# A change to a kernel

A Trainium2 kernel in raw Bass. Each change is traced through the code before it is run; then its result is given, and at the end why.

## The inputs

From the reference program:

~~~python
kernel_name = 'mk_sandwich_d1_jaxref_r8_5f4898'
~~~

The reference program's inputs, by name, type and shape:

~~~text
L0_attn_hidden_states: float32 [8, 256, 256]
L0_attn_in_proj_w: float32 [10304, 256]
L0_attn_conv_w: float32 [6144, 4]
L0_attn_conv_b: float32 [6144]
L0_attn_dt_bias: float32 [64]
L0_attn_A_log: float32 [64]
L0_attn_D: float32 [64]
L0_attn_norm_w: float32 [4096]
L0_attn_out_proj_w: float32 [256, 4096]
L0_ffn_gate_w: float32 [8, 256]
L0_ffn_expert_fc1: float32 [8, 176, 256]
L0_ffn_expert_fc2: float32 [8, 176, 256]
L0_ffn_expert_proj: float32 [8, 256, 176]
L0_ffn_shared_fc1: float32 [704, 256]
L0_ffn_shared_fc2: float32 [704, 256]
L0_ffn_shared_proj: float32 [256, 704]
L0_ffn_shared_gate_w: float32 [1, 256]
~~~

## The kernel

This version passes the check below. Parts that the changes do not touch are left out, as marked.

~~~python
import concourse.bass as bass
from concourse import mybir
from contextlib import ExitStack
def mamba_moe_sandwich_kernel(nc, x_d, wx_d, wz_d, wo_d, par_d, wdt_d, dtb_d, alog_d,
                              wf_d, wg_d, sq_const_d, mask_d, tie_d, l_const_d, r_const_d, f_hot_d, out_d):
    fp32, f32r, bf16 = mybir.dt.float32, mybir.dt.float32r, mybir.dt.bfloat16
    ALU = mybir.AluOpType
    ACT = mybir.ActivationFunctionType
    AX = mybir.AxisListType
    NBATCH, SEQ, HID = 8, 256, 256
    TOK = NBATCH * SEQ
    TILES = TOK // 128
    KH = HID // 128
    GROUPS, HPG, P = 8, 8, 64
    HEADS = GROUPS * HPG
    CT = HPG * P // 128
    CONVT = CT + 2
    TAPS = 4
    PAIRS = NBATCH // 2
    UT = 2 * SEQ
# ... lines 21 to 24 left out
    INTER = HEADS * P
# ... lines 26 to 28 left out
    CHUNKS = TOK // UT
# ... lines 30 to 34 left out
    BLK = 3
    BORDER = (0, 2, 1)
    outer = ExitStack()
    with outer:
        def sem(name):
            return outer.enter_context(nc.semaphore(name))
        def need(eng, s, value):
            if isinstance(value, int) and value <= 0:
                return
            eng.wait_ge(s, value)
        cs_parts = nc.dram_tensor("cs_parts", (GROUPS, LROWS, NBATCH * BLK * 128), bf16, kind="Internal").ap()
        def make_sb(stack):
            return lambda name, shape, dt: stack.enter_context(nc.sbuf_tensor(name, shape, dt))
        sb = make_sb(outer)
        PS = outer.enter_context(nc.psum_tensor("PS", [128, 8, 512], fp32))
        xnT_hi = sb("xnT_hi", [128, KH, TOK], f32r)
        xnT_lo = sb("xnT_lo", [128, KH, TOK], f32r)
        outT = sb("outT", [128, KH, TOK], fp32)
# ... lines 53 to 58 stand in the diff
        wraw = sb("wraw", [128, KH * CONVT * 128], fp32)
        praw = sb("praw", [128, NPAR], fp32)
        wx_hi = sb("wx_hi", [128, KH, CONVT * 128], f32r)
        wx_lo = sb("wx_lo", [128, KH, CONVT * 128], f32r)
        wz_hi = sb("wz_hi", [128, KH, CT * 128], f32r)
        wz_lo = sb("wz_lo", [128, KH, CT * 128], f32r)
        wo_hi = sb("wo_hi", [128, CT, HID], f32r)
        wo_lo = sb("wo_lo", [128, CT, HID], f32r)
        par_a = sb("par_a", [128, PA], fp32)
        xT = sb("xT", [128, 2, CT, UT], fp32)
        BC = sb("BC", [128, 2, 2, UT], fp32)
        acc = sb("acc", [128, 3, UT], fp32)
        mask = sb("mask", [128, BLK * 128], fp32)
        L = sb("L", [DROWS, 2, 2, BLK * 128], bf16)
# ... lines 73 to 77 left out
        sb = make_sb(s0)
# ... lines 79 to 86 left out
        st = sb("st", [128, TILES, 6], fp32)
# ... lines 88 to 121 left out
        s_ms = sem("s0_memset")
        s_dtT = sem("s0_dt_copied")
        s_dtt = sem("s0_dt_turned")
        QT = TILES // 4
        a_done, z_done, t_done, cb_done = sem("a_done"), sem("z_done"), sem("t_done"), sem("cb_done")
        d_done, yt_done, o_done = sem("decay_done"), sem("yT_done"), sem("proj_done")
        t0_done, xs_done, zs_done = sem("tap3_done"), sem("conv_silu_done"), sem("z_silu_done")
        exp_done = sem("exp_done")
        sq_done, hi_done = sem("y_squared"), sem("g_hi_done")
        wx_hi_done, wz_hi_done, wo_hi_done, wo_scaled = sem("wx_hi_done"), sem("wz_hi_done"), sem("wo_hi_done"), sem("wo_scaled")
        cbm_done, conv_done, tap_link, m_done = sem("cb_masked"), sem("conv_done"), sem("tap_link"), sem("m_done")
        y_done, xdt_done, oacc_done = sem("y_done"), sem("xdt_done"), sem("proj_added")
        pa_done, pd_done = sem("conv_params_ready"), sem("skip_params_ready")
        ssq_link, gy_done, lo_done = sem("squares_added"), sem("gated_done"), sem("g_lo_done")
# ... lines 136 to 141 stand in the diff
        PD = PS[:, 2:4, :]
        def load_lr(sp, g, q, b, bt):
            need(sp, d_done, BLK * (bt - 2) + BLK)
            n = 2 * q + b
            src = cs_parts[g, :, BLK * 128 * n:BLK * 128 * n + BLK * 128]
            sp.dma_start(L[0:LROWS, b, :, :], src.unsqueeze(1).to_broadcast([LROWS, 2, BLK * 128])).then_inc(l_in[b], 16)
            rows = src.rearrange("(p h) t -> p h t", h=HPG)
            for c in range(2):
                for s in range(2):
                    t = 256 * c + 64 * s
                    sp.dma_start(R[LROWS:SUMS, b, c, s, :, :], rows[:, :, t:t + 64]).then_inc(r_in[b], 16)
        def in_proj(pe, bank, whi, wlo, c0, q, s):
            n = 0
            for lhs, rhs in ((whi, xnT_hi), (whi, xnT_lo), (wlo, xnT_hi)):
                for k in range(KH):
                    mm = pe.matmul(PS[:, bank, :], lhs[:, k, c0:c0 + 128], rhs[:, k, UT * q:UT * q + UT],
                                   start=(n == 0), stop=(n == 3 * KH - 1))
                    n += 1
            mm.then_inc(s, 1)
# ... lines 161 to 164 left out
        def tap3(act, g, v, k):
# ... lines 166 to 169 left out
            act.activation(acc[:, k % 3, :], PS[:, XBANK[k], :], ACT.Identity,
                           scale=par_a[:, TAPS * k + TAPS - 1:TAPS * k + TAPS],
                           bias=par_a[:, TAPS * CONVT + k:TAPS * CONVT + k + 1]).then_inc(t0_done, 1)
# ... lines 173 to 181 left out
        def split_x_hi(act, g, k):
            act.wait_ge(s_raw, 48 * g + 16)
            need(act, a_done, CONVT * PAIRS * g - CONVT + k + 1)
            act.activation(wx_hi[:, :, 128 * k:128 * k + 128], wraw_x[:, :, 128 * k:128 * k + 128],
                           ACT.Copy).then_inc(wx_hi_done, 1)
        def split_z_hi(act, g, ct):
            act.wait_ge(s_raw, 48 * g + 32)
            need(act, z_done, CT * PAIRS * g - CT + ct + 1)
            act.activation(wz_hi[:, :, 128 * ct:128 * ct + 128], wraw_z[:, :, 128 * ct:128 * ct + 128],
                           ACT.Copy).then_inc(wz_hi_done, 1)
# ... lines 192 to 219 left out
        with nc.Block() as block:
            @block.sync
            def _(sp):
                for i in range(4):
                    sp.dma_start(x_v[:, QT * i:QT * i + QT, :], xd_v[:, QT * i:QT * i + QT, :]).then_inc(s_x0[i], 16)
                for dst, src in ((ident, sq_const_d[:, 0:128]), (umask, sq_const_d[:, 128:256]),
                                 (sufmask, sq_const_d[:, 256:384]), (mask, mask_d), (dtb, dtb_d),
                                 (alog, alog_d), (l_const, l_const_d), (r_const, r_const_d)):
                    sp.dma_start(dst[:, :], src).then_inc(s_c0, 16)
                sp.dma_start(wdt_raw[:, :, :], wdt_d.rearrange("p (k n) -> p k n", k=KH)).then_inc(s_c0, 16)
                sp.dma_start(praw[:, :], par_d[0, :, :]).then_inc(s_par, 16)
                sp.dma_start(wraw[:, :], wx_d[0, :, :]).then_inc(s_raw, 16)
                sp.wait_ge(wx_lo_done, CONVT)
                sp.dma_start(wraw[:, 0:KH * CT * 128], wz_d[0, :, :]).then_inc(s_raw, 16)
                for i in range(PARTS):
                    sp.wait_ge(s_p, i + 1)
                    for hf in range(2):
# ... lines 237 to 248 stand in the diff
                    pool.tensor_copy(L[:, b, :, :], l_const[:, :].rearrange("p (s n) -> p s n", s=2)).then_inc(s_ms, 1)
                    for c in range(2):
                        pool.tensor_copy(R[:, b, c, :, :, :].rearrange("p s h i -> p s (h i)"),
                                         r_const[:, :].unsqueeze(1).to_broadcast([DROWS, 2, HPG * 64])).then_inc(s_ms, 1)
# ... lines 253 to 259 left out
                pool.memset(outT[:, :, :], 0.0).then_inc(s_ms, 1)
            @block.vector
            def _(dve):
                def stats(i):
                    a, b = QT * i, QT * i + QT
                    dve.wait_ge(s_x0[i], 16)
                    for t in range(a, b):
                        ins = dve.bn_stats(st[:, t, :], x_v[:, t, :])
                    ins.then_inc(s_stat, 1)
                    dve.wait_ge(s_stat, 2 * i + 1)
                    for t in range(a, b):
                        ins = dve.bn_aggr(mv[:, t, :], st[:, t, :])
                    ins.then_inc(s_stat, 1)
                def normalise(i):
# ... lines 274 to 277 left out
                    for t in range(a, b):
                        ins = dve.tensor_scalar(xn[:, t, :], x_v[:, t, :], mv[:, t, 0:1], rstd[:, t:t + 1],
                                                ALU.subtract, ALU.mult)
                    ins.then_inc(s_xn, 1)
# ... lines 282 to 334 left out
            def _(act):
                act.wait_ge(s_ms, 1)
                for i in range(4):
                    act.wait_ge(s_stat, 2 * i + 2)
                    act.activation(std[:, QT * i:QT * i + QT], mv[:, QT * i:QT * i + QT, 1], ACT.Sqrt,
                                   bias=epsc[:, 0:1]).then_inc(s_sqrt, 1)
# ... lines 341 to 384 left out
            def _(pe):
                pe.wait_ge(s_c0, 16 * 9)
                for i in range(4):
                    pe.wait_ge(s_xn, i + 1)
                    for k in range(KH):
                        for t in range(QT):
                            mm = pe.transpose(PS[:, KH * i + k, 128 * t:128 * t + 128],
# ... lines 392 to 394 left out
                for i in range(4):
                    pe.wait_ge(s_lo0, max(KH * i + 2, i + 3))
                    n = 0
                    for lhs, rhs in ((wdt_hi, xnT_hi), (wdt_lo, xnT_hi), (wdt_hi, xnT_lo)):
                        for k in range(KH):
                            mm = pe.matmul(PS[0:HEADS, 2 + i, :], lhs[:, k, :], rhs[:, k, 512 * i:512 * i + 512],
# ... lines 401 to 422 left out
        sb = make_sb(mamba)
# ... lines 424 to 438 left out
        with nc.Block() as block:
# ... lines 440 to 463 left out
            def _(pe):
# ... lines 465 to 479 left out
                def decay(u, b, bt, n):
# ... lines 481 to 485 left out
                    for s in range(2):
                        mm = pe.matmul(PS[:, 2 + s, :], L[:, b, s, 128 * blk:128 * blk + 128],
                                       R[:, b, min(blk, 1), s, :, :], start=True, stop=True)
                    mm.then_inc(d_done, 1)
                def turn_x(u, up, b, bt, c):
# ... lines 491 to 494 left out
                    for ct in range(CT):
                        mm = pe.transpose(PT[:, 128 * ct:128 * ct + 128], xT[:, up, ct, t:t + 128], ident[:, :])
                    mm.then_inc(t_done, 1)
                def y_t(par, bt, half):
# ... lines 499 to 502 left out
                    for cc in range(2):
                        ct = 2 * half + cc
                        for c in range(2):
                            for s in range(2):
# ... lines 507 to 510 left out
                                mm = pe.matmul(o, lhs, rhs, start=(c == 0), stop=(c == 1))
                    mm.then_inc(yt_done, 1)
                def project(g, u, m):
                    if m == 0:
                        pe.wait_ge(lo_done, 4 * u + 4)
                        pe.wait_ge(wo_lo_done, CT * g + CT)
                        pe.wait_ge(cbm_done, min(2 * u + 4, 2 * PAIRS * GROUPS) if isinstance(u, int) else 2 * u + 4)
                    else:
                        pe.wait_ge(oacc_done, KH * u + m)
                    for ct in range(CT):
                        for n, (lhs, rhs) in enumerate(((wo_hi, g_hi), (wo_hi, g_lo), (wo_lo, g_hi))):
                            mm = pe.matmul(PO, lhs[:, ct, 128 * m:128 * m + 128], rhs[:, ct, :],
                                           start=(ct == 0 and n == 0), stop=(ct == CT - 1 and n == 2))
                    mm.then_inc(o_done, 1)
# ... lines 525 to 574 left out
                            c_by_b(v, 1 - up, 0, 2 * v)
                c_by_b(0, 0, 0, 0)
                decay(0, 0, 0, 0)
                groups(pe, body)
# ... lines 579 to 584 stand in the diff
            def _(act):
                def z_silu(u, ct):
                    act.wait_ge(z_done, CT * u + ct + 1)
                    need(act, gy_done, 4 * u - 1 + ct // 2)
                    act.activation(sz[:, ct, :], PS[:, ZBANK[ct], :], ACT.Silu).then_inc(zs_done, 1)
                def decay_exp(par, bt, n):
                    act.wait_ge(d_done, BLK * bt + n + 1)
                    need(act, yt_done, 2 * bt - 2)
                    act.activation(M[:, par, BORDER[n], :, :].rearrange("p h (s i) -> p s h i", s=2),
                                   PD.rearrange("p s (h i) -> p s h i", i=64), ACT.Exp).then_inc(exp_done, 1)
                def square(bt, half):
                    n = 2 * bt + half
                    act.wait_ge(y_done, n + 1)
                    need(act, ssq_link, 2 * n - 2)
                    act.activation(y2[:, half, :, :], y[:, half, :, :], ACT.Square).then_inc(sq_done, 1)
                def gated_hi(u, b, bt, half):
                    n = 2 * bt + half
                    act.wait_ge(gy_done, n + 1)
                    need(act, o_done, KH * u)
                    act.activation(g_hi[:, 2 * half:2 * half + 2, SEQ * b:SEQ * b + SEQ], gy[:, half, :, :],
                                   ACT.Copy).then_inc(hi_done, 1)
                def split_o(g, ct):
                    act.wait_ge(wo_scaled, CT * g + ct + 1)
                    need(act, o_done, KH * PAIRS * g)
                    act.activation(wo_hi[:, ct, :], wraw_o[:, ct, :], ACT.Copy).then_inc(wo_hi_done, 1)
                def body(g, last):
                    for q in range(PAIRS):
# ... lines 612 to 666 left out
                        gated_hi(u, 0, bt - 1, 0)
# ... lines 668 to 674 left out
                            for k in range(3, CONVT):
                                split_x_hi(act, g + 1, k)
                        z_silu(u, 3)
                groups(act, body)
# ... lines 679 to 687 stand in the diff
                    dve.wait_ge(cb_done, bt + 1)
                    need(dve, m_done, BLK * bt)
                    dve.tensor_tensor(cbm[:, :], PO[:, 0:BLK * 128], mask[:, :], ALU.mult).then_inc(cbm_done, 1)
                def decay_cb(par, bt, n):
                    if n == 0:
                        dve.wait_ge(cbm_done, bt + 1)
                    dve.wait_ge(exp_done, BLK * bt + n + 1)
                    blk = BORDER[n]
                    dve.scalar_tensor_tensor(M[:, par, blk, :, :], M[:, par, blk, :, :], 1.0,
                                             cbm[:, 128 * blk:128 * blk + 128].unsqueeze(1).to_broadcast([128, HPG, 128]),
                                             ALU.min, ALU.mult).then_inc(m_done, 1)
                def add_skip(g, up, b, bt, half):
# ... lines 700 to 704 left out
                    for cc in range(2):
                        ct = 2 * half + cc
                        ins = dve.scalar_tensor_tensor(y[:, half, cc, :], xT[:, up, ct, SEQ * b:SEQ * b + SEQ],
                                                       par_d_sb[:, ct:ct + 1], PY[:, cc, :], ALU.mult, ALU.add)
                    ins.then_inc(y_done, 1)
# ... lines 710 to 716 left out
                def add_proj(q, u, m):
                    dve.wait_ge(o_done, KH * u + m + 1)
                    o = outT[:, m, UT * q:UT * q + UT]
                    dve.tensor_tensor(o, PO, o, ALU.add).then_inc(oacc_done, 1)
# ... lines 721 to 794 left out
                end = 2 * PAIRS * GROUPS
# ... lines 796 to 801 left out
            def _(pool):
                def gate(u, b, bt, half):
                    n = 2 * bt + half
                    pool.wait_ge(y_done, n + 1)
                    pool.wait_ge(zs_done, CT * u + 2 * half + 2)
                    need(pool, hi_done, n - 1)
                    need(pool, lo_done, n - 1)
                    pool.tensor_tensor(gy[:, half, :, :], y[:, half, :, :],
                                       sz[:, 2 * half:2 * half + 2, SEQ * b:SEQ * b + SEQ], ALU.mult).then_inc(gy_done, 1)
                def gated_lo(b, bt, half):
                    cts, ts = slice(2 * half, 2 * half + 2), slice(SEQ * b, SEQ * b + SEQ)
                    pool.wait_ge(hi_done, 2 * bt + half + 1)
                    pool.tensor_tensor(g_lo[:, cts, ts], gy[:, half, :, :], g_hi[:, cts, ts].bitcast(fp32),
                                       ALU.subtract).then_inc(lo_done, 1)
                def add_squares(q, b, bt, half):
                    n = 2 * bt + half
                    pool.wait_ge(sq_done, n + 1)
                    tok = ssq[:, UT * q + SEQ * b:UT * q + SEQ * b + SEQ]
                    for cc in range(2):
                        need(pool, ssq_link, 2 * n + cc)
                        pool.tensor_tensor(tok, tok, y2[:, half, cc, :], ALU.add).then_inc(ssq_link, 1)
# ... lines 823 to 834 left out
                def body(g, last):
                    for q in range(PAIRS):
# ... lines 837 to 860 left out
                        gate(u, 0, bt, 0)
                        gated_lo(0, bt, 0)
                        if q == 0:
                            split_o(g, (0, 1))
                        add_squares(q, 0, bt, 0)
                        if q == 2 and not last:
                            for k in range(3, CONVT):
                                split_x_lo(pool, g + 1, k)
                        gate(u, 0, bt, 1)
# ... lines 870 to 880 stand in the diff
        END = CHUNKS * FT
        EARLY = CHUNKS * AHEAD
        PSTEPS = [(c, f) for c in range(CHUNKS) for f in range(AHEAD)]
        BUF = (1, 0, 2)
        x1 = sb("x1", [128, TILES, HID], fp32)
        xo = sb("xo", [128, TILES, HID], fp32)
        wf_raw = sb("wf_raw", [128, 2, 768], fp32)
        wf_hi = sb("wf_hi", [128, AHEAD, 768], f32r)
        wf_lo = sb("wf_lo", [128, AHEAD, 768], f32r)
# ... lines 890 to 896 stand in the diff
        st = [sb(f"st_{i}", [128, TILES, 6], fp32) for i in range(2)]
        mv = [sb(f"mv_{i}", [128, TILES, 2], fp32) for i in range(2)]
        std = [sb(f"std_{i}", [128, TILES], fp32) for i in range(2)]
        rstd = [sb(f"rstd_{i}", [128, TILES], fp32) for i in range(2)]
        scl = sb("scl", [128, TILES], fp32)
        shf = [sb(f"shf_{i}", [128, TILES], fp32) for i in range(2)]
        NLG = ROUTES + 1
        wg_raw = sb("wg_raw", [128, KH, NLG], fp32)
        wg_hi = sb("wg_hi", [128, KH, NLG], f32r)
# ... lines 906 to 919 left out
        sl = sb("sl", [128, 2, UT], fp32)
        hm = sb("hm", [128, 2 + EARLY, UT], fp32)
        hc = sb("hc", [128, 2, UT], fp32)
        h_hi = sb("h_hi", [128, CHUNKS, UT], f32r)
# ... lines 924 to 931 stand in the diff
        s_gh, s_gl, s_lg, s_lc, s_lt = sem("s2_gate_w_hi"), sem("s2_gate_w_lo"), sem("s2_logits"), sem("s2_logits_copied"), sem("s2_logits_turned")
        s_link, s_q, s_e, s_cp = sem("s2_dve_link"), sem("s2_shifted_logits"), sem("s2_exp"), sem("s2_route_parts")
        s_ct, s_cc = sem("s2_combT"), sem("s2_combT_copied")
        f1_done, f2_done, g_done, p_done = sem("fc1_done"), sem("fc2_done"), sem("route_weight_done"), sem("moe_proj_done")
        sl_done, hhi_done, wfh_done = sem("fc1_silu_done"), sem("h_hi_done"), sem("moe_w_hi_done")
        hm_done, hc_done, fa_done = sem("h_done"), sem("h_scaled"), sem("moe_proj_added")
# ... lines 938 to 942 left out
        def pair_loop(eng, body):
            body(AHEAD, 1, 1, BUF[AHEAD - 1], False)
            body(AHEAD + 1, 2, 0, 1, False)
            with eng.Fori(1, (FT - AHEAD) // 2 - 1) as i:
                body(2 * i + AHEAD, i + 1, 1, 0, False)
# ... lines 948 to 957 stand in the diff
                for f in range(2):
                    sp.dma_start(wf_raw[:, f, :], wf_d[f, :, :]).then_inc(s_f[f], 16)
                sp.dma_start(x1[:, :, :], xd_v).then_inc(s_in[0], 16)
                for dst, src in ((wg_raw[:, :, :], wg_d.rearrange("p (k n) -> p k n", k=KH)),
                                 (tie[:, :], tie_d), (hot_raw[:, :], f_hot_d)):
                    sp.dma_start(dst, src).then_inc(s_in[1], 16)
                def reload(f, par):
                    sp.wait_ge(wfl_done, f + 1)
                    sp.dma_start(wf_raw[:, par, :], wf_d[f + 2, :, :]).then_inc(s_f[par], 16)
                for f in range(AHEAD):
                    reload(f, f % 2)
                def body(f, filled, par, before, last):
                    if not last:
                        reload(f, par)
                pair_loop(sp, body)
                for i in range(CHUNKS):
                    sp.wait_ge(s_o4, i + 1)
                    sp.dma_start(out_v[:, quarter(i), :], xo[:, quarter(i), :]).then_inc(s_out, 16)
# ... lines 976 to 988 stand in the diff
                    for k in range(KH):
                        for t in range(QT):
                            mm = pe.transpose(PS[:, 2 + k, 128 * t:128 * t + 128],
                                              xo[:, QT * i + t, 128 * k:128 * k + 128], ident[:, :])
# ... lines 993 to 998 stand in the diff
                            for k in range(KH):
                                w0 = 256 * k + 128 * which
                                mm = pe.matmul(PS[:, 4 + 2 * which + j_parity(j, c), :], whl[:, par, w0:w0 + 128],
                                               xhl[:, k, UT * c:UT * c + UT],
                                               start=(n == 0), stop=(n == 3 * KH - 1))
                                n += 1
                        mm.then_inc(f2_done if which else f1_done, 1)
                def j_parity(j, c):
                    return j % 2 if isinstance(j, int) else c % 2
# ... lines 1008 to 1012 left out
                def logits(i):
                    pe.wait_ge(s_gl, 1)
                    pe.wait_ge(s_l2, KH * i + KH if i < 2 else KH * CHUNKS)
                    n = 0
                    for lhs, rhs in ((wg_hi, xnT_hi), (wg_lo, xnT_hi), (wg_hi, xnT_lo)):
                        for k in range(KH):
                            mm = pe.matmul(PS[0:NLG, i, :], lhs[:, k, :], rhs[:, k, UT * i:UT * i + UT],
                                           start=(n == 0), stop=(n == 3 * KH - 1))
                            n += 1
                    mm.then_inc(s_lg, 1)
                def route_weight(f, c):
                    hot = f_hot[:, 128 * f:128 * f + 128] if isinstance(f, int) else f_hot[:, bass.ds(128 * f, 128)]
# ... lines 1025 to 1035 stand in the diff
                    pe.wait_ge(fa_done, END - CHUNKS + i + 1)
                    if i < 2:
                        pe.wait_ge(hm_done, END)
                    else:
                        pe.wait_ge(hc_done, END)
                    for t in range(QT):
                        for k in range(KH):
# ... lines 1043 to 1062 stand in the diff
                logits(1)
                early(2)
                logits(2)
                early(3)
# ... lines 1067 to 1069 left out
                pe.wait_ge(s_lc, CHUNKS)
                for t in range(TILES):
                    mm = pe.transpose(PS[:, 0, NLG * t:NLG * t + NLG], lgT[:, 128 * t:128 * t + 128], ident[0:NLG, 0:NLG])
                mm.then_inc(s_lt, 1)
# ... lines 1074 to 1076 left out
                cps = PS[0:CROWS, 2:4, :].bitcast(bf16).rearrange("p b t -> p (b t)")
                for t in range(TILES):
                    mm = pe.transpose(cps[:, 128 * t:128 * t + 128],
                                      cparts[:, t, :, :].rearrange("p a r -> p (a r)"), ident_b[:, :])
                mm.then_inc(s_ct, 1)
                early(9)
                pe.wait_ge(s_cc, 1)
                route_weight(0, 0)
                route_weight(0, 1)
# ... lines 1086 to 1094 stand in the diff
                        j = CHUNKS * f + c
                        pe.wait_ge(hc_done, j - 1)
                        hidden(j, par, c)
                        route_weight(f, c)
                        project(j - 2, par if c >= 2 else before, (c - 2) % CHUNKS)
                pair_loop(pe, body)
                project(END - 2, 0, CHUNKS - 2)
                turn_sum(0)
                project(END - 1, 0, CHUNKS - 1)
                for i in range(1, CHUNKS):
                    turn_sum(i)
            @block.scalar
            def _(act):
                def split(f, filled, par, buf):
                    act.wait_ge(s_f[par], 16 * (filled + 1))
                    if isinstance(f, int) and f < AHEAD + 2:
                        need(act, p_done, CHUNKS * (f - 2))
                    else:
                        act.wait_ge(p_done, CHUNKS * (f - 1))
                    act.activation(wf_hi[:, buf, :], wf_raw[:, par, :], ACT.Copy).then_inc(wfh_done, 1)
                def row_std(i):
                    act.wait_ge(s_v2, i + 1)
                    act.activation(std[0][:, quarter(i)], v2[:, quarter(i)], ACT.Sqrt, bias=epsc[:, 0:1]).then_inc(s_sd, 1)
                def scaled(i):
# ... lines 1119 to 1125 stand in the diff
                    act.activation(std[1][:, quarter(i)], mv[1][:, quarter(i), 1], ACT.Sqrt, bias=epsc[:, 0:1]).then_inc(s_sd2, 1)
                def normed(i):
                    act.wait_ge(s_f2, i + 1)
                    for t in range(QT):
                        n = QT * i + t
                        act.activation(xo[:, n, :], x1[:, n, :], ACT.Identity, scale=rstd[1][:, n:n + 1],
                                       bias=shf[1][:, n:n + 1]).then_inc(s_n, 1)
                def high_x(i):
                    for k in range(KH):
                        act.wait_ge(s_t2, KH * i + k + 1)
                        act.activation(xnT_hi[:, k, UT * i:UT * i + UT], PS[:, 2 + k, :], ACT.Copy).then_inc(s_h2, 1)
                def silu(j, par):
                    act.wait_ge(f1_done, j + 1)
                    need(act, hm_done, j - 1)
                    act.activation(sl[:, par, :], PS[:, 4 + par, :], ACT.Silu).then_inc(sl_done, 1)
                def copy_logits(i):
                    act.wait_ge(s_lg, i + 1)
                    act.activation(lgT[:, UT * i:UT * i + UT], PS[0:NLG, i, :], ACT.Copy).then_inc(s_lc, 1)
                def high(j, c):
# ... lines 1145 to 1176 stand in the diff
                copy_logits(0)
                copy_logits(1)
                silu(2, 0)
                copy_logits(2)
# ... lines 1181 to 1186 left out
                act.activation(sm[:, :], lg[:, :, E], ACT.Exp, scale=-1.0).then_inc(s_e, 1)
# ... lines 1188 to 1203 left out
                for i in range(CHUNKS):
                    act.wait_ge(s_ag4, 2 * i + 2)
                    act.activation(std[0][:, quarter(i)], mv[0][:, quarter(i), 1], ACT.Sqrt, bias=epsc[:, 0:1]).then_inc(s_sd4, 1)
                    act.wait_ge(s_f4, i + 1)
                    for t in range(QT):
                        n = QT * i + t
                        act.activation(xo[:, n, :], rows_ps(BANK4[i], t), ACT.Identity, scale=rstd[0][:, n:n + 1],
                                       bias=shf[0][:, n:n + 1]).then_inc(s_sc4, 1)
            @block.vector
            def _(dve):
                links = [0]
                def linked(ins):
                    links[0] += 1
                    ins.then_inc(s_link, 1)
                    dve.wait_ge(s_link, links[0])
# ... lines 1219 to 1225 stand in the diff
                    linked(ins)
                    dve.tensor_tensor(v2[:, quarter(i)], rn2[:, quarter(i)], mv[0][:, quarter(i), 1], ALU.mult).then_inc(s_v2, 1)
                def scales(i):
                    q = quarter(i)
                    dve.wait_ge(s_sd, i + 1)
                    linked(dve.reciprocal(rstd[0][:, q], std[0][:, q]))
                    linked(dve.tensor_tensor(scl[:, q], rstd[0][:, q], rn[:, q], ALU.mult))
                    dve.scalar_tensor_tensor(shf[0][:, q], mv[0][:, q, 0], -1.0, scl[:, q], ALU.mult, ALU.mult).then_inc(s_f1, 1)
                def stats2(i):
                    dve.wait_ge(s_x1, i + 1)
                    for t in range(QT):
                        ins = dve.bn_stats(st[1][:, QT * i + t, :], x1[:, QT * i + t, :])
                    ins.then_inc(s_ag2, 1)
                    dve.wait_ge(s_ag2, 2 * i + 1)
                    for t in range(QT):
                        ins = dve.bn_aggr(mv[1][:, QT * i + t, :], st[1][:, QT * i + t, :])
                    ins.then_inc(s_ag2, 1)
                def scales2(i):
                    q = quarter(i)
                    dve.wait_ge(s_sd2, i + 1)
                    linked(dve.reciprocal(rstd[1][:, q], std[1][:, q]))
                    dve.scalar_tensor_tensor(shf[1][:, q], mv[1][:, q, 0], -1.0, rstd[1][:, q], ALU.mult, ALU.mult).then_inc(s_f2, 1)
                def low_x(i):
                    for k in range(KH):
                        dve.wait_ge(s_h2, KH * i + k + 1)
                        dve.tensor_tensor(xnT_lo[:, k, UT * i:UT * i + UT], PS[:, 2 + k, :],
                                          xnT_hi[:, k, UT * i:UT * i + UT].bitcast(fp32), ALU.subtract).then_inc(s_l2, 1)
                def gated(j, par, slot):
                    dve.wait_ge(sl_done, j + 1)
                    dve.wait_ge(f2_done, j + 1)
                    dve.tensor_tensor(hm[:, slot, :], PS[:, 6 + par, :], sl[:, par, :], ALU.mult).then_inc(hm_done, 1)
                def early(p):
                    c, f = PSTEPS[p]
                    gated(p, p % 2, 2 + CHUNKS * f + c)
                def routed(j, par, slot):
                    dve.wait_ge(g_done, j + 1)
                    need(dve, hlo_done, j - 1)
                    dve.tensor_tensor(hc[:, par, :], PS[:, par, :], hm[:, slot, :], ALU.mult).then_inc(hc_done, 1)
# ... lines 1264 to 1295 stand in the diff
                    early(p)
                early(4)
                dve.wait_ge(s_lt, 1)
                linked(dve.tensor_copy(lg[:, :, :], PS[:, 0, 0:TILES * NLG].rearrange("p (t r) -> p t r", t=TILES)))
# ... lines 1300 to 1305 left out
                dve.tensor_reduce(mx[:, :], pr[:, :, :], AX.X, ALU.add)
# ... lines 1307 to 1332 left out
                dve.tensor_copy(combT[:, :], PS[0:CROWS, 2:4, :].bitcast(bf16).rearrange("p b t -> p (b t)")).then_inc(s_cc, 1)
                early(9)
                for j in range(EARLY):
                    dve.wait_ge(hm_done, j + 1)
# ... lines 1337 to 1343 left out
                def body(f, filled, par, before, last):
                    for c in range(CHUNKS):
                        j = CHUNKS * f + c
                        gated(j, c % 2, c % 2)
                        dve.wait_ge(hm_done, j + 1)
# ... lines 1349 to 1352 left out
                def stats4(i):
                    dve.wait_ge(s_tr4, i + 1)
                    for t in range(QT):
                        ins = dve.bn_stats(st[0][:, QT * i + t, :], rows_ps(BANK4[i], t))
                    ins.then_inc(s_ag4, 1)
                    dve.wait_ge(s_ag4, 2 * i + 1)
                    for t in range(QT):
                        ins = dve.bn_aggr(mv[0][:, QT * i + t, :], st[0][:, QT * i + t, :])
                    ins.then_inc(s_ag4, 1)
# ... lines 1362 to 1366 left out
                def residual(i):
                    dve.wait_ge(s_sc4, QT * i + QT)
                    dve.tensor_tensor(xo[:, quarter(i), :], xo[:, quarter(i), :], x1[:, quarter(i), :], ALU.add).then_inc(s_o4, 1)
# ... lines 1370 to 1380 left out
                residual(2)
                residual(3)
            @block.gpsimd
            def _(pool):
                def split(f, buf, par):
                    pool.wait_ge(wfh_done, f + 1)
                    pool.tensor_tensor(wf_lo[:, buf, :], wf_raw[:, par, :], wf_hi[:, buf, :].bitcast(fp32),
                                       ALU.subtract).then_inc(wfl_done, 1)
                def residual(i):
                    need(pool, s_xo, QT * i + QT)
                    pool.tensor_tensor(x1[:, quarter(i), :], x1[:, quarter(i), :], xo[:, quarter(i), :], ALU.add).then_inc(s_x1, 1)
                def low(j, c):
# ... lines 1393 to 1407 stand in the diff
                    low(j, j % CHUNKS)
                    if j == 7:
                        split(AHEAD, 1, 1)
                def body(f, filled, par, before, last):
                    for c in range(CHUNKS):
                        low(CHUNKS * f + c, c)
                        if c == 2 and not (isinstance(f, int) and f == FT - 1):
                            split(f + 1, 1 - par, 1 - par)
                pair_loop(pool, body)
def kernel(L0_attn_hidden_states, L0_attn_in_proj_w, L0_attn_conv_w, L0_attn_conv_b, L0_attn_dt_bias,
# ... lines 1418 to 1424 left out
    G, CT, HID, INTER, GN, H = 8, 4, 256, 4096, 1024, 64
# ... lines 1426 to 1440 left out
    par = np.concatenate([tiles(by_group(bcx(cw), 4), CT + 2), tiles(by_group(bcx(cb)), CT + 2),
# ... lines 1442 to 1456 left out
    after = one(np.arange(128)[None, None, :] > 64 * np.arange(2)[None, :, None] + np.arange(64)[:, None, None])
    after = np.stack([after, 0 * after, after], axis=2)
# ... lines 1459 to 1464 left out
    ins = dict(x=x, wx=k_major(by_group(bcx(np.concatenate([wx, wB, wC])), HID)), wz=k_major(wz.reshape(G, -1, HID)),
# ... lines 1466 to 1478 left out
~~~

## The check

Each version is built for the chip and then run in the instruction-level simulator with its race detector on. The run must end, and the outputs must be finite and agree with the reference within bounds. A version can fail by a data race, a semaphore race, a deadlock, NaN or inf, wrong values, a read of memory that it has not written, or a refusal by the build. The simulator fills memory that was never written with NaN and refuses most reads of bytes that still belong to an earlier tile. The race detector takes semaphore waits and drains, with what follows from them, as order. Queue order serves between TensorE's matmuls and transposes, except in the row-tile case below; on another engine it does not order a compute instruction's write after an earlier compute instruction's read, whatever the distance. It also counts as data races, when nothing orders them, two engines on one PSUM bank and 32-partition quadrant, reads included; two matmuls from different row tiles of one tiling mode into one bank and quadrant; and two Pool instructions in which different Q7 cores both read or both write the same 16 partitions, the cores being counted from each operand's start partition. A wait on an engine's compute instruction covers its earlier compute instructions. Most reads of SBUF or PSUM bytes last written under another tensor's name are refused, padding included.

## Change 1, to the kernel above

~~~diff
--- before.py
+++ after.py
@@ -53,6 +53,7 @@
         ident = sb("ident", [128, 128], fp32)
         ssq = sb("ssq", [128, TOK], fp32)
         epsc = sb("epsc", [128, 1], fp32)
+        ones = sb("ones", [128, 1], fp32)
         mamba = ExitStack()
         sb = make_sb(mamba)
         dt_sb = sb("dt_sb", [128, TILES, GROUPS, HPG], fp32)
@@ -136,6 +137,20 @@
         wx_lo_done, wz_lo_done, wo_lo_done = sem("wx_lo_done"), sem("wz_lo_done"), sem("wo_lo_done")
         l_in = [sem(f"l_in{b}") for b in range(2)]
         r_in = [sem(f"r_in{b}") for b in range(2)]
+        s_var, s_tr = sem("s2_var_psum"), sem("s2_outT_turned")
+        BANK1 = (0, 2, 4, 0)
+        def rows_ps(bank, i):
+            return PS[:, bank + i // 2, HID * (i % 2):HID * (i % 2) + HID]
+        def turn_out(pe, i):
+            for t in range(QT):
+                for k in range(KH):
+                    mm = pe.transpose(rows_ps(BANK1[i], t)[:, 128 * k:128 * k + 128],
+                                      outT[:, k, UT * i + 128 * t:UT * i + 128 * t + 128], ident[:, :])
+            mm.then_inc(s_tr, 1)
+        def sum_squares(pe, i):
+            for t in range(QT * i, QT * i + QT):
+                mm = pe.matmul(PS[:, 7, t:t + 1], ssq[:, 128 * t:128 * t + 128], ones[:, :], start=True, stop=True)
+            mm.then_inc(s_var, 1)
         PT = PS[:, 4, :]
         PO = PS[:, 6, :]
         PY = PS[:, 5, :].rearrange("p (c t) -> p c t", c=2)
@@ -237,12 +252,13 @@
                         sp.dma_start(cs_parts[:, HPG * i:HPG * i + HPG, CSN * hf:CSN * hf + CSN],
                                      csp[i][HEADS * hf:HEADS * hf + HEADS, :]).then_inc(s_scr, 16)
                 sp.wait_ge(s_scr, 16 * PARTS * 2)
-                sp.wait_ge(s_ms, 8)
+                sp.wait_ge(s_ms, 9)
                 load_lr(sp, 0, 0, 0, 0)
                 load_lr(sp, 0, 0, 1, 1)
             @block.gpsimd
             def _(pool):
                 pool.memset(epsc[:, :], EPS).then_inc(s_ms, 1)
+                pool.memset(ones[:, :], 1.0).then_inc(s_ms, 1)
                 pool.memset(ssq[:, :], 0.0).then_inc(s_ms, 1)
                 pool.wait_ge(s_c0, 16 * 9)
                 def constant_rows(b):
@@ -579,6 +595,14 @@
                 end = 2 * PAIRS * GROUPS
                 y_t(1, end - 1, 0)
                 y_t(1, end - 1, 1)
+                pe.wait_ge(zs_done, CT * PAIRS * GROUPS)
+                pe.wait_ge(exp_done, BLK * end)
+                for i in range(2):
+                    pe.wait_ge(oacc_done, KH * (PAIRS * (GROUPS - 1) + i + 1))
+                    turn_out(pe, i)
+                for i in range(3):
+                    pe.wait_ge(ssq_link, 8 * (PAIRS * (GROUPS - 1) + i + 1))
+                    sum_squares(pe, i)
                 project(GROUPS - 1, PAIRS * GROUPS - 1, 0)
                 project(GROUPS - 1, PAIRS * GROUPS - 1, 1)
             @block.scalar
@@ -679,9 +703,10 @@
                 end = 2 * PAIRS * GROUPS
                 gated_hi(PAIRS * GROUPS - 1, 0, end - 2, 1)
                 square(end - 2, 1)
-                for half in range(2):
-                    gated_hi(PAIRS * GROUPS - 1, 1, end - 1, half)
-                    square(end - 1, half)
+                gated_hi(PAIRS * GROUPS - 1, 1, end - 1, 0)
+                gated_hi(PAIRS * GROUPS - 1, 1, end - 1, 1)
+                square(end - 1, 0)
+                square(end - 1, 1)
             @block.vector
             def _(dve):
                 def mask_cb(bt):
@@ -870,11 +895,13 @@
                 groups(pool, body)
                 u, q = PAIRS * GROUPS - 1, PAIRS - 1
                 gated_lo(0, 2 * u, 1)
+                gate(u, 1, 2 * u + 1, 0)
+                gated_lo(1, 2 * u + 1, 0)
+                gate(u, 1, 2 * u + 1, 1)
+                gated_lo(1, 2 * u + 1, 1)
                 add_squares(q, 0, 2 * u, 1)
-                for half in range(2):
-                    gate(u, 1, 2 * u + 1, half)
-                    gated_lo(1, 2 * u + 1, half)
-                    add_squares(q, 1, 2 * u + 1, half)
+                add_squares(q, 1, 2 * u + 1, 0)
+                add_squares(q, 1, 2 * u + 1, 1)
         mamba.close()
         sb = make_sb(outer)
         AHEAD = 3
@@ -890,7 +917,6 @@
         combT = sb("combT", [CROWS, TOK], bf16)
         f_hot = sb("f_hot", [CROWS, FT * 128], bf16)
         hot_raw = sb("hot_raw", [CROWS, FT * 128], fp32)
-        ones = sb("ones", [128, 1], fp32)
         rn = sb("rn", [128, TILES], fp32)
         rn2 = sb("rn2", [128, TILES], fp32)
         v2 = sb("v2", [128, TILES], fp32)
@@ -924,8 +950,8 @@
         h_lo = sb("h_lo", [128, CHUNKS, UT], f32r)
         s_in = [sem(f"s2_in{i}") for i in range(2)]
         s_f = [sem(f"moe_weights_in{i}") for i in range(2)]
-        s_on, s_var, s_rn = sem("s2_ones"), sem("s2_var_psum"), sem("s2_std")
-        s_tr, s_ag, s_v2, s_sd = sem("s2_outT_turned"), sem("s2_stats"), sem("s2_variance"), sem("s2_row_std")
+        s_rn = sem("s2_std")
+        s_ag, s_v2, s_sd = sem("s2_stats"), sem("s2_variance"), sem("s2_row_std")
         s_f1, s_xo, s_x1 = sem("s2_scales"), sem("s2_scaled"), sem("s2_residual")
         s_ag2, s_sd2, s_f2, s_n = sem("s2_stats2"), sem("s2_row_std2"), sem("s2_scales2"), sem("s2_normed")
         s_t2, s_h2, s_l2, s_z = sem("s2_xT"), sem("s2_hi"), sem("s2_lo"), sem("s2_outT_zeroed")
@@ -948,10 +974,10 @@
                 body(2 * i + AHEAD + 1, i + 2, 0, 1, False)
             body(FT - 2, FT // 2 - 1, 1, 0, True)
             body(FT - 1, FT // 2, 0, 1, True)
+        def sum_bank(j):
+            return 6 if isinstance(j, int) and 3 <= j < EARLY - 2 and j % 2 else 2
         def quarter(i):
             return slice(QT * i, QT * i + QT)
-        def rows_ps(bank, i):
-            return PS[:, bank + i // 2, HID * (i % 2):HID * (i % 2) + HID]
         with nc.Block() as block:
             @block.sync
             def _(sp):
@@ -976,13 +1002,6 @@
                 sp.wait_ge(s_out, 16 * CHUNKS)
             @block.tensor
             def _(pe):
-                def turn_out(i):
-                    need(pe, s_xo, QT * i)
-                    for t in range(QT):
-                        for k in range(KH):
-                            mm = pe.transpose(rows_ps(0, t)[:, 128 * k:128 * k + 128],
-                                              outT[:, k, UT * i + 128 * t:UT * i + 128 * t + 128], ident[:, :])
-                    mm.then_inc(s_tr, 1)
                 def turn_normed(i):
                     pe.wait_ge(s_n, QT * i + QT)
                     need(pe, s_l2, KH * i)
@@ -993,6 +1012,8 @@
                         mm.then_inc(s_t2, 1)
                 def hidden(j, par, c):
                     need(pe, hm_done, j - 1)
+                    if isinstance(j, int) and j == 0:
+                        pe.wait_ge(s_rn, 1)
                     for which in range(2):
                         n = 0
                         for whl, xhl in ((wf_hi, xnT_hi), (wf_hi, xnT_lo), (wf_lo, xnT_hi)):
@@ -1025,11 +1046,16 @@
                     pe.matmul(PS[:, c % 2, :], hot, combT[:, UT * c:UT * c + UT], start=True, stop=True).then_inc(g_done, 1)
                 def project(j, par, c):
                     pe.wait_ge(hlo_done, j + 1)
-                    need(pe, fa_done, j)
+                    bank = sum_bank(j)
+                    if isinstance(j, int) and 3 <= j < EARLY - 2:
+                        pe.wait_ge(fa_done, j - 1)
+                        pe.wait_ge(hm_done, EARLY)
+                    else:
+                        need(pe, fa_done, j)
                     for m in range(KH):
                         w0 = 512 + 128 * m
                         for n, (whl, hhl) in enumerate(((wf_hi, h_hi), (wf_hi, h_lo), (wf_lo, h_hi))):
-                            mm = pe.matmul(PS[:, 2 + m, :], whl[:, par, w0:w0 + 128], hhl[:, c, :],
+                            mm = pe.matmul(PS[:, bank + m, :], whl[:, par, w0:w0 + 128], hhl[:, c, :],
                                            start=(n == 0), stop=(n == 2))
                     mm.then_inc(p_done, 1)
                 def turn_sum(i):
@@ -1043,20 +1069,17 @@
                             mm = pe.transpose(rows_ps(BANK4[i], t)[:, 128 * k:128 * k + 128],
                                               outT[:, k, UT * i + 128 * t:UT * i + 128 * t + 128], ident[:, :])
                     mm.then_inc(s_tr4, 1)
-                pe.wait_ge(s_on, 1)
-                for t in range(TILES):
-                    mm = pe.matmul(PS[:, 4, t:t + 1], ssq[:, 128 * t:128 * t + 128], ones[:, :], start=True, stop=True)
-                mm.then_inc(s_var, 1)
-                turn_out(0)
-                turn_out(1)
+                sum_squares(pe, CHUNKS - 1)
+                turn_out(pe, 2)
+                pe.wait_ge(s_xo, QT)
+                turn_out(pe, 3)
+                pe.wait_ge(s_xo, 2 * QT)
                 turn_normed(0)
-                turn_out(2)
-                pe.wait_ge(s_rn, 1)
+                turn_normed(1)
+                pe.wait_ge(s_xo, 3 * QT)
                 early(0)
-                turn_normed(1)
-                turn_out(3)
+                turn_normed(2)
                 early(1)
-                turn_normed(2)
                 turn_normed(3)
                 pe.wait_ge(s_xo, TILES)
                 logits(0)
@@ -1086,9 +1109,10 @@
                 for j in range(2, EARLY):
                     if 8 + j < EARLY:
                         early(8 + j)
-                    project(j - 2, BUF[(j - 2) // CHUNKS], (j - 2) % CHUNKS)
                     pe.wait_ge(hc_done, j - 1)
                     route_weight(j // CHUNKS, j % CHUNKS)
+                    project(j - 2, BUF[(j - 2) // CHUNKS], (j - 2) % CHUNKS)
+                pe.wait_ge(fa_done, EARLY - 2)
                 def body(f, filled, par, before, last):
                     pe.wait_ge(wfl_done, f + 1)
                     for c in range(CHUNKS):
@@ -1119,7 +1143,7 @@
                     act.wait_ge(s_f1, i + 1)
                     for t in range(QT):
                         n = QT * i + t
-                        act.activation(xo[:, n, :], rows_ps(0, t), ACT.Identity, scale=scl[:, n:n + 1],
+                        act.activation(xo[:, n, :], rows_ps(BANK1[i], t), ACT.Identity, scale=scl[:, n:n + 1],
                                        bias=shf[0][:, n:n + 1]).then_inc(s_xo, 1)
                 def row_std2(i):
                     act.wait_ge(s_ag2, 2 * i + 2)
@@ -1145,32 +1169,32 @@
                     act.wait_ge(hc_done, j + 1)
                     need(act, p_done, j - 3)
                     act.activation(h_hi[:, c, :], hc[:, c % 2, :], ACT.Copy).then_inc(hhi_done, 1)
-                act.wait_ge(s_var, 1)
-                act.activation(rn[:, :], PS[:, 4, 0:TILES], ACT.Sqrt, scale=1.0 / INTER, bias=epsc[:, 0:1]).then_inc(s_rn, 1)
+                act.wait_ge(s_var, CHUNKS)
+                act.activation(rn[:, :], PS[:, 7, 0:TILES], ACT.Sqrt, scale=1.0 / INTER, bias=epsc[:, 0:1]).then_inc(s_rn, 1)
+                row_std(0)
+                row_std(1)
+                scaled(0)
+                row_std(2)
+                scaled(1)
                 split(0, 0, 0, BUF[0])
-                row_std(0)
-                scaled(0)
-                split(1, 0, 1, BUF[1])
-                row_std(1)
-                scaled(1)
                 row_std2(0)
+                scaled(2)
                 normed(0)
-                row_std(2)
-                scaled(2)
+                row_std(3)
                 high_x(0)
+                scaled(3)
                 row_std2(1)
                 normed(1)
-                split(2, 1, 0, BUF[2])
-                row_std(3)
-                scaled(3)
+                split(1, 0, 1, BUF[1])
                 high_x(1)
                 row_std2(2)
                 normed(2)
-                act.wait_ge(s_in[1], 16 * 3)
-                act.activation(wg_hi[:, :, :], wg_raw[:, :, :], ACT.Copy).then_inc(s_gh, 1)
+                split(2, 1, 0, BUF[2])
                 high_x(2)
                 row_std2(3)
                 normed(3)
+                act.wait_ge(s_in[1], 16 * 3)
+                act.activation(wg_hi[:, :, :], wg_raw[:, :, :], ACT.Copy).then_inc(s_gh, 1)
                 high_x(3)
                 silu(0, 0)
                 silu(1, 1)
@@ -1219,7 +1243,7 @@
                 def stats(i):
                     dve.wait_ge(s_tr, i + 1)
                     for t in range(QT):
-                        ins = dve.bn_stats(st[0][:, QT * i + t, :], rows_ps(0, t))
+                        ins = dve.bn_stats(st[0][:, QT * i + t, :], rows_ps(BANK1[i], t))
                     linked(ins)
                     for t in range(QT):
                         ins = dve.bn_aggr(mv[0][:, QT * i + t, :], st[0][:, QT * i + t, :])
@@ -1264,32 +1288,33 @@
                 def add_up(j, c):
                     dve.wait_ge(p_done, j + 1)
                     o = outT[:, :, UT * c:UT * c + UT]
-                    dve.tensor_tensor(o, PS[:, 2:4, :], o, ALU.add).then_inc(fa_done, 1)
+                    bank = sum_bank(j)
+                    dve.tensor_tensor(o, PS[:, bank:bank + KH, :], o, ALU.add).then_inc(fa_done, 1)
                 dve.tensor_copy(ident_b[:, :], ident[:, :])
                 dve.wait_ge(s_rn, 1)
                 linked(dve.reciprocal(rn[:, :], rn[:, :]))
                 linked(dve.tensor_tensor(rn2[:, :], rn[:, :], rn[:, :], ALU.mult))
                 stats(0)
+                stats(1)
                 scales(0)
-                stats(1)
+                stats(2)
+                scales(1)
                 stats2(0)
-                scales(1)
+                scales(2)
                 scales2(0)
-                stats(2)
+                stats(3)
                 stats2(1)
-                scales(2)
+                scales(3)
+                low_x(0)
                 scales2(1)
-                low_x(0)
-                stats(3)
                 stats2(2)
-                scales(3)
+                low_x(1)
                 scales2(2)
-                low_x(1)
                 stats2(3)
+                low_x(2)
+                scales2(3)
                 dve.wait_ge(s_gh, 1)
                 dve.tensor_tensor(wg_lo[:, :, :], wg_raw[:, :, :], wg_hi[:, :, :].bitcast(fp32), ALU.subtract).then_inc(s_gl, 1)
-                scales2(3)
-                low_x(2)
                 dve.tensor_copy(f_hot[:, :], hot_raw[:, :])
                 low_x(3)
                 for p in range(4):
@@ -1393,15 +1418,14 @@
                     pool.wait_ge(hhi_done, j + 1)
                     pool.tensor_tensor(h_lo[:, c, :], hc[:, c % 2, :], h_hi[:, c, :].bitcast(fp32),
                                        ALU.subtract).then_inc(hlo_done, 1)
-                pool.memset(ones[:, :], 1.0).then_inc(s_on, 1)
-                split(0, BUF[0], 0)
                 pool.wait_ge(s_in[0], 16)
                 residual(0)
+                residual(1)
+                split(0, BUF[0], 0)
+                residual(2)
                 split(1, BUF[1], 1)
-                residual(1)
-                residual(2)
+                residual(3)
                 split(2, BUF[2], 0)
-                residual(3)
                 pool.wait_ge(s_tr, CHUNKS)
                 pool.memset(outT[:, :, :], 0.0).then_inc(s_z, 1)
                 for j in range(EARLY):
~~~

### Trace

1. The hunks in order.
- `ones` moves to the outer stack, `[128,1]` fp32, allocated before the mamba stack.
- `s_var`, `s_tr`, `BANK1 = (0, 2, 4, 0)`, `rows_ps`, `turn_out`, `sum_squares` (bank 7, columns 0 to 15) are made early.
- `s_ms` wait goes from 8 to 9, and a Pool memset of `ones` is added as the second increment.
- The PE tail of the mamba block gets two waits, `turn_out` 0 and 1 (banks 0-1, 2-3) and `sum_squares` 0..2 before the last `project`.
- The act tail and the Pool tail are reordered.
- `sum_bank` picks bank 2 or 6; `project` and `add_up` use it.
- The last block's PE, act, dve and Pool orders change; `s_on` goes away; the variance moves from bank 4 to bank 7.

2. `s_ms`. Increments: epsc 1, ones 2, ssq 3, then per b one L copy and two R copies, 3 each, total 9 for two b's. Formerly 2+6=8, now 3+6=9, so `sp.wait_ge(s_ms, 9)` fits. The act wait `s_ms >= 1` covers epsc, still first. The outT memset comes last and was 9, now 10. A left-out wait on 9 for outT cannot be seen.

3. PE tail, PSUM banks. `turn_out(pe, 0)` writes banks 0-1, `turn_out(pe, 1)` banks 2-3. Who read those last? Banks 2-3 are `PD`, read by `decay_exp`; `pe.wait_ge(exp_done, BLK * end)` is the total count of 3·64=192, so those reads have ended. Banks 0, 1 and 7 belong to XBANK/ZBANK, whose values are left out. `pe.wait_ge(zs_done, CT * PAIRS * GROUPS)` = 128 covers all z reads, and as act runs in queue order, that wait covers act's earlier instructions, tap3 included. DVE reads of x banks (the conv taps) must precede `conv_done`, which the silu and hence y depend on; y_t's last inputs depend on them as well. Bank 7: c_by_b writes PO, bank 6, so 7 is an XBANK or ZBANK and is covered likewise.

4. Does any of these waits block for ever? The last `zs_done` is z_silu(u,3) in the last group's body, which needs `gy_done` 4u-1+1 = 4u, met by earlier gates. `exp_done` 192 needs all decays, which are issued before y_t(end-1). `oacc_done` for i=0: 2·(28+1)=58, i=1: 60. Total before the last project: u=0..30 are done, 62. Projects for u=30 precede in PE order, so 58 and 60 hold once DVE adds. `ssq_link` per pair q: 2 batches × 2 halves × 2 cc = 8. For i=0,1,2: 8·29=232, 240, 248. The last `ssq_link` total is 256. Pool's squares for u ≤ 30 are before the tail; bt = 2·30+1 = 61 gives n=123 and count 248 after it. If add_squares of u=30, half 1 is delayed into body u=31, it still precedes that tail and needs `sq_done` and the `ssq_link` of Pool's own earlier adds, not the last project. The act side: square(end-2,1) etc. follow, with `ssq_link` need.

5. The act tail against the Pool tail. Act: gated_hi(0,e-2,1), square(e-2,1), gated_hi(e-1,0), gated_hi(e-1,1), square(e-1,0), square(e-1,1). Pool: gated_lo(0,62,1), gate(63,0), gated_lo, gate(63,1), gated_lo, add_squares(62,1), add_squares(63,0), add_squares(63,1).
Gate(63,0) has n=126: y_done 127, hi_done ≥125, lo_done ≥125. gate(63,1) needs hi ≥126, lo ≥126. lo is 126 after gated_lo(62,1), which is n=125. All earlier.
square(62,1): n=125, needs ssq_link ≥248. Pool reaches 248 after n=123, before the tail; n=124 is done in the body too, as the tail's first add is n=125. So 250 holds at tail entry.
square(63,0): n=126 needs ssq_link ≥250, met. square(63,1): n=127 needs 252, after add_squares n=125, which needs sq_done 126, given by square(62,1). Good.
DVE: add_skip writes y[half] and its guards are in left-out lines. y(63,0) overwrites y(62,0), read by square(62,0) and gate(62,0). y(63,1) overwrites y(62,1), read by square(62,1), issued before in act. If add_skip waits on `sq_done`, these counts remain in n order. gated_hi(63,1) before square(63,0) needs gy_done 128, which needs gate(63,1), y_done 128, hence y_t(63,1): PE issues it before its new waits. No dependence on square(63,0) unless add_skip(63,1) waited sq_done 127; its slot y[1] needs only count n-1, i.e. 126, given. Closed as far as the printed lines show.

6. The last project waits lo_done 4·31+4=128, reached before squares now. PE's sum_squares(2) waits ssq_link 248, no cycle.

7. `sum_squares` orders. ssq columns for chunk i: 128·t for t in 4i..4i+3 equals UT·i.. so q=i. Value read after 8·(28+i+1), all groups' q=i adds done. For q=2, u=30: 248. Pool's in-place adds are complete at that count. Bank 7 with start=True and stop=True per column: clearing bits is harmless, since every column is written once. Old bank data unaffected.

8. `turn_out` reads outT for chunk i after oacc_done 58 and 60: add_proj for u=28+i, both m, so complete. Its operands are fp32 with `ident`, as before.

9. Block end. The final block begins after the Block's exit, which orders engines as it did. sum_squares(3) then runs with all ssq final; the ssq tail is in Pool of the previous block. turn_out(2) writes banks 4-5: `PT` and `PY` reads were in the previous block. turn_out(3) writes banks 0-1 after s_xo ≥ QT=4: scaled(0) has 4 increments, so act has read them. DVE's stats(0) reads banks 0-1: scaled(0) waits s_f1 1, after scales(0), which waits s_sd ≥1 from s_v2 1 after stats(0). Ordered. Then `s_xo` 8 before turn_normed(0) on banks 2-3: scaled(1) read them; stats(1) before scales(1). Good. s_xo 12 before early(0), whose banks are 4+par (par 0: 4 and 6): scaled(2) done, banks 4-5 read.

10. Same-bank clash: turn_out(2) writing 4-5 while rn reads bank 7: distinct. sum_squares(3) writes bank 7 while act waits `s_var` ≥ CHUNKS=4: counts 1+1+1+1 by PE in order. early(1) writes banks 5 and 7; hidden(0) waits s_rn, so bank 7's read is over. early(1) is later in PE order.

11. turn_normed(i) writes 2+k; needs s_n 4i+4 and `need(s_l2, KH*i)`; it transposes xo. turn_normed(1) back to back with (0): waits s_l2 2, low_x(0). Deadlock walk follows. Act order: rn, row_std0, row_std1, scaled0, row_std2, scaled1, split0, row_std2(0), scaled2, normed0, row_std3, high_x0, scaled3, row_std2(1), normed1...
DVE: stats0, stats1, scales0, stats2, scales1, stats2(0), scales2, scales2(0), stats3, ...
row_std1 needs stats1 (s_tr 2, given). scaled0 needs scales0, after stats1. row_std2 needs stats(2), s_tr 3, PE turn_out(2) free of s_xo. DVE stats(2) is before scales(1); fine. scaled1 needs scales1. split0 needs wf DMA. row_std2(0): stats2(0) needs s_x1 1: Pool residual(0) needs s_xo 4. Good. scaled2: scales(2), needs s_sd 3, given. normed0: scales2(0) needs s_sd2 1, given. stats(3) on DVE needs turn_out(3), after s_xo 4. row_std3 then. high_x0: s_t2 from turn_normed(0), needs s_xo 8, s_n 4. Fine. DVE after stats3: stats2(1) needs s_x1 2, residual(1), s_xo 8 — done. scales(3) needs s_sd 4, row_std3, needs stats3. scaled3 needs scales3. DVE low_x0 needs s_h2 2, act high_x0 precedes scaled3. row_std2(1) needs stats2(1). normed1 needs scales2(1), s_sd2 2; ok. turn_normed(1): s_n 8, s_l2 2. split1: needs wf DMA only (p_done need ≤0). high_x1, row_std2(2) needs stats2(2), residual(2): s_xo 12, Pool after split0 (wfh_done 1). ok. DVE stats2(2) then low_x1 then scales2(2): s_sd2 3 from row_std2(2). Act high_x1 before. normed2 ok.

12. PE at this point: s_xo 12, early(0), turn_normed(2). early(0) is hidden with bank parity 0: wf needs wfl_done, split0: Pool. Chunk indices: PSTEPS[0] = (0,0), j 0. It needs xnT of chunk 0 (s_l2 2). p 1 = (0,1), chunk 0 f=1: wfl 2, Pool split(1) after residual(2), needs wfh 2, act split1 before high_x1. ok. turn_normed(2) needs s_n 12, s_l2 4. split(2) on act waits s_f[0] ≥ 32: the reload after wfl_done 1. Pool split0 done. ok. high_x2: act before row_std2(3): stats2(3) needs s_x1 4: Pool residual(3) needs s_xo 16, scaled3 done; Pool split1 ahead of it ok. DVE low_x1, scales2(2), stats2(3), low_x2 (needs high_x2), scales2(3) needs row_std2(3), after high_x2. normed3 after. turn_normed(3): s_n 16, s_l2 6. early(1) needs hm_done? j-1=0. Fine. gh after normed3, then high_x3; DVE waits s_gh then low_x3. Consistent. p 1's act silu comes after high_x3, fine.

13. xo reuse: residual on Pool reads xo quarter, normed(i) writes xo later via s_f2, which rests on s_x1. ok. turn_normed reads xo after.

14. `split(0)` reads wf_raw after wf_hi: memory aliasing of mamba with the new sb tensors is after the block end. `ones` as outer at an earlier address: fine; memset precedes via block ends to the mamba PE.

15. `project` alternation. EARLY=12. sum_bank: j in 3..9 odd → 6, so 3,5,7,9; others bank 2. Banks 6-7 also serve hidden's second product up to j=11. project(3) waits hm_done 12: all gated done? project(3) is called at loop j=5. With (8+j < 12) only j=2 and j=3 issue early(10) and early(11), so PE has issued all hidden products by j=5. DVE's gated 10 and 11 lie in left-out lines, but nothing printed makes them depend on project(3). All gated reads of banks 6-7 end at hm_done 12, so project(3) is safe.

16. `fa_done` j-1: project(5) on bank 6 waits 4, covering add_up(3). project(4) on bank 2 waits 3, covering add_up(2). project(9) waits 8, covering add_up(7). project(10) takes the else branch with 10. outT in-place adds: add_up(j) rereads the columns of add_up(j-4); p_done j+1 implies fa_done j-1, so that write is complete.

17. Before the body, hidden(12) writes banks 4 and 6; `pe.wait_ge(fa_done, EARLY - 2)` = 10 covers add_up(9). Does DVE do add_up(9) before gated(12)? The call is in left-out lines. In the old order project(j-2) needed add_up(j-3) before route_weight(j), so add_up(j-3) came no later than just before routed(j). A lag of two after routed(j) gives fa_done 10 after j=11; the printed body on PE projects j-2 in the same way. No printed line contradicts it.

18. route_weight(j) now precedes project(j-2). It waits hc_done j-1, routed(j-2), which rests on g_done j-1 (issued two trips before) and hlo_done j-3. Bank j%2 was read by routed(j-2). Banks 0-1 and 2-3 or 6-7 do not meet. For j=2: hc_done 1 needs g_done 1 and hm_done 1, both before. The high copy waits p_done j-3, unchanged in count. No cycle.

19. logits(0) in bank 0 still follows `pe.wait_ge(s_xo, TILES)`, so scaled(3) has read banks 0-1. Pool's outT memset waits s_tr 4, all four transposes, two from the earlier block. `s_on` has no remaining printed use.

20. Weighing: no fault was met in the printed lines. The riskiest new access is project(3) to banks 6-7, closed by `pe.wait_ge(hm_done, EARLY)` and, before hidden(12), by the fa_done wait. The residual risk is a hang from the unseen add_up and gated placements in DVE's early loop, or an unseen `s_ms` count. The forecast is a pass.

Verdict before the run: it passes the check (chance of passing: 77 in 100).

### Result

The version passed the check.

## Why change 1 passed

A near version failed with a data race:

~~~text
PsumBankConflict: PSUM bank conflict (core 0): PE WRITE(PS) and the earlier Activation READ(PS) both use PSUM bank 1, partitions 0-31, and nothing orders them: the earlier instruction is Activation instruction #1091 and engine PE is only synchronized with Activation instructions through #1088.
Prior Instruction I-5275 : ACT Activation wait:S[gated_done]>=124 out=[dt.float32@sz_set+1536:[[2048, 128], [1, 512]]] in=[dt.float32@PS_set+512:[[4096, 128], [1, 512]], 0, 1, 0] func=ActivationFunctionType.Silu  update:S[z_silu_done]++1
[cut]
~~~

From that version to this one:

~~~diff
--- before.py
+++ after.py
@@ -596,4 +596,6 @@
                 y_t(1, end - 1, 0)
                 y_t(1, end - 1, 1)
+                pe.wait_ge(zs_done, CT * PAIRS * GROUPS)
+                pe.wait_ge(exp_done, BLK * end)
                 for i in range(2):
                     pe.wait_ge(oacc_done, KH * (PAIRS * (GROUPS - 1) + i + 1))
~~~

The riskiest move is `turn_out(pe, 0)` into the end of the mamba block. `BANK1[0]` is 0, so `rows_ps` for t = 2 and 3 writes PSUM bank 1 while the scalar engine may still be busy there.

The near version's message shows that reader. The earlier instruction is a Silu from `PS_set+512`, bank 1, to `sz_set+1536`, which is ct = 3. Its wait `gated_done>=124` equals 4u - 1 + 1 with u = 31. It is therefore `z_silu(31, 3)`, the last of 128, Activation #1091, while PE was ordered only through #1088. The PE instruction is not named; it is likely a transpose of `turn_out(pe, 0)`.

The existing `oacc_done` waits of 58 and 60 concern u = 28 and 29, so they say nothing about u = 31. `pe.wait_ge(zs_done, CT * PAIRS * GROUPS)` asks for 4·4·8 = 128, exactly that Silu's increment, and closes the pair.

The rule comes from the message and the stated check, and the PSUM page of the Trainium skill agrees: two engines may not use one bank and quadrant at once, reads included.

The other added line, `pe.wait_ge(exp_done, BLK * end)`, asks for 192 and covers the exponentials' reads of banks 2 and 3 before `turn_out(pe, 1)`. Whether it is needed alone is not run.

On a chip. No chip run of this version is shown, and a pass in the simulator leaves that open.

The trace in hindsight. The forecast was right. Step 3 decided it: it asked who last read the early transposes' banks and closed banks 0, 1 and 7 with the `zs_done` wait of 128 and banks 2-3 with the `exp_done` wait of 192.



Step 3 rested on unprinted values of `XBANK` and `ZBANK` and on unprinted convolution lines; the near message now shows `z_silu` with ct = 3 reading bank 1. Steps 2, 5, 12, 15 and 17 also leaned on left-out lines, and step 9 on the order at a block's exit. The pass settles for this checker the doubts about a hang from the placement of `add_up` and `gated`, and about an unseen `s_ms` count.

To carry over. When PSUM writes are moved ahead into the tail of a phase, find for each bank the last reader on every other engine, and check that a wait reaches that reader's final count, since a wait on the data's producer may cover only earlier units.
